# A change to a kernel

A Trainium2 kernel in raw Bass. Each change is traced through the code before it is run; then its result is given, and at the end why.

## The inputs

From the reference program:

~~~python
kernel_name = 'mk_seq_preln_d1_jaxref_r8_e315f4'
~~~

The reference program's inputs, by name, type and shape:

~~~text
L0_attn_x: float32 [1, 2048, 128]
L0_attn_W_in: float32 [576, 128]
L0_attn_dw_weight: float32 [256, 4]
L0_attn_dw_bias: float32 [256]
L0_attn_W_bc: float32 [4096, 256]
L0_attn_W_out: float32 [128, 256]
L0_attn_skip: float32 [256]
L0_attn_A_log: float32 [32, 32]
L0_attn_dt_bias: float32 [32]
L0_ffn_W1: float32 [512, 128]
L0_ffn_b1: float32 [512]
L0_ffn_W2: float32 [128, 512]
L0_ffn_b2: float32 [128]
L0_ffn_scale: float32 []
~~~

## The kernel

This version passes the check below. Parts that the changes do not touch are left out, as marked.

~~~python
from contextlib import ExitStack
import numpy as np
import concourse.bass as bass
from concourse import mybir
F32 = mybir.dt.float32
BF16 = mybir.dt.bfloat16
ALU = mybir.AluOpType
ACT = mybir.ActivationFunctionType
P = 128
T = 2048
DM = 128
DI = 256
NH = 32
NS = 32
DH = DI // NH
KC = 4
FF = 512
L = 32
TB = 256
NB = T // TB
CH = TB // L
G = NH // 4
GC = G * CH
HG = GC // 2
TT = T // P
NQ = 4
U = G * TB
LN_EPS = 1e-5
NORM_EPS = 1e-8
DT_MIN, DT_MAX, K_MAX = 1e-4, 0.1, 0.5
FG = 4
FT = T // FG
def mixer_kernel(nc, a):
    with ExitStack() as ctx:
        def sb(name, shape, dt=F32):
            return ctx.enter_context(nc.sbuf_tensor(name, shape, dt))
        def sem(name):
            return ctx.enter_context(nc.semaphore(name))
        w_in = sb("w_in", [P, 2 * DI + 2 * NH])
        w_bc = sb("w_bc", [P, 2, NQ * NH * NS])
        w_out = sb("w_out", [P, 2, DM])
        conv_w = sb("conv_w", [P, 2, KC])
        conv_b = sb("conv_b", [P, 2])
        skip = sb("skip", [P, 2])
        dt_bias = sb("dt_bias", [P, NH])
        sel3 = sb("sel3", [3 * NH, NH * NS], BF16)
        coef = sb("coef", [P, NH * NS])
        a_ch = sb("a_ch", [P, G])
        band = sb("band", [P, 60])
        ident = sb("ident", [P, P])
        causal = sb("causal", [P, L])
        one = sb("one", [P, 1])
        junk = sb("junk", [P, 1])
        a_exp = sb("a_exp", [P, NS])
        ln_stats = sb("ln_stats", [P, TT, 6])
        ln_mv = sb("ln_mv", [P, TT, 2])
        ln_rstd = sb("ln_rstd", [P, TT])
        xnT = sb("xnT", [P, T])
        x1 = xnT[:, :].rearrange("p (i d) -> p i d", d=DM)
        x4 = sb("x4", [P, TB])
        xt = sb("xt", [P, 2, DM])
        raw = sb("raw", [P, NQ, GC, L])
        x4b = sb("x4b", [3 * NH, TB], BF16)
        rt = sb("rt", [P, TB])
        rt3_all = sb("rt3", [P, NQ, TB], BF16)
        rt3 = rt3_all[0:3 * NH]
# ... lines 67 to 71 left out
        Z = sb("Z", [P, 2, GC, L + 1])
        S = sb("S", [P, 2, GC, L + 1])
        E = sb("E", [P, 2, GC, L])
        C = sb("C", [P, 2, GC, L])
        VR = sb("VR", [P, 2, TB + KC - 1])
        V = sb("V", [P, 2, TB])
        GS = sb("GS", [P, 2, TB])
        YG = sb("YG", [P, 2, TB])
# ... lines 80 to 82 left out
        VT = E[:, 1, GC - 16:, :].rearrange("p (a c) l -> p a c l", a=2)
# ... lines 84 to 91 left out
        conv = raw_flat[:, 1, 1408:1920].rearrange("p (h t) -> p h t", h=2)
        kin = raw_flat[:, 2, 0:1024].rearrange("p (c k g d) -> p c k g d", c=CH, k=2, g=G)
        hist = raw_flat[:, 3, 0:1024].rearrange("p (c k g d) -> p c k g d", c=CH, k=2, g=G)
        st = [carry] + [hist[:, c] for c in range(1, CH)] + [carry]
        GM = raw[:, 0]
        ET = raw[:, 0:2]
        sq = C[:, 0].rearrange("p a b -> p (a b)").rearrange("p (k c) -> p k c", k=2)
        xT4 = raw[:, 0].rearrange("p a b -> p (a b)")
        xres = raw[:, 2].rearrange("p a b -> p (a b)")
        xsplit = [raw[:, 1].rearrange("p a b -> p (a b)").bitcast(BF16)[:, T * k:T * k + T] for k in range(2)]
        xsplit.append(raw[:, 3].rearrange("p a b -> p (a b)").bitcast(BF16)[:, 0:T])
        xin = E[:, 0].rearrange("p a b -> p (a b)").rearrange("p (i d) -> p i d", d=DM)
        par = C[:, :].rearrange("p a b c -> p (a b c)")[:, 0:TT * 4 * NH].rearrange("p (i k h) -> p i k h", k=4, h=NH)
        tmpf = C[:, :].rearrange("p a b c -> p (a b c)")[:, 2048:4096].rearrange("p (k i h) -> p k i h", k=4, h=NH)
# ... lines 106 to 110 left out
        scale = wv[:, 1156:1157]
# ... lines 112 to 116 left out
        ps = ctx.enter_context(nc.psum_tensor("ps", [P, 8, 512], F32))
        psf = ps[:, :, :].rearrange("p b c -> p (b c)")
        def slot(gh):
            return psf[:, 1024 * gh:1024 * gh + 1024]
        def slot3(gh):
            return slot(gh).rearrange("p (a l) -> p a l", l=L)
        head_loaded = sem("head_loaded")
# ... lines 124 to 131 left out
        x4_ready = sem("x4_ready")
# ... lines 133 to 147 left out
        vt_ready = sem("vt_ready")
        w_mm = sem("w_mm")
        sq_ready = sem("sq_ready")
        raw_ready = sem("raw_ready")
        nrm_mm = sem("nrm_mm")
        preload = sem("preload")
        root = sem("root")
        rt_step = sem("rt_step")
        rt3_ready = sem("rt3_ready")
        r_mm = sem("r_mm")
        normed = sem("normed")
        ec = sem("ec")
        ec_pool = sem("ec_pool")
        et_ready = sem("et_ready")
        psi_ready = sem("psi_ready")
        ub_zero = sem("ub_zero")
# ... lines 164 to 184 left out
        o_mm = sem("o_mm")
        o_step = sem("o_step")
        stored = sem("stored")
        REC = 2 * 2 * L
        EC = 22
        EC_OF = {(i, gh): i + 11 * gh for i in range(1, 12) for gh in range(2)}
        RT = 15
        ORDER = tuple((q, gh) for gh in range(2) for q in range(4))
        SLOT = (3, 0, 1, 0, 1, 0, 1, 0)
        AFTER = (0, 0, 0, 2, 3, 4, 5, 6)
        PRO_XN = 2 * TT + 2 + 1
        PRO_EXP = 2 * TT + 2 + TT + 3
        PRO_PAR = PRO_EXP + 21
        PRO_SPLIT = PRO_PAR + 4
        PRO_ACT = 1 + 4 + 3 + 4
        FV_XN = 4 + TT
        block = ctx.enter_context(nc.Block())
        head = [(w_in, a["w_in"]), (ident, a["ident"]), (coef, a["sel"]), (a_ch, a["A_ch"]), (conv_w, a["conv_w"]),
                (conv_b, a["conv_b"]), (skip, a["skip"])]
        rest = [(band, a["band"]), (causal, a["causal"]), (w_out, a["w_out"])]
        NHEAD = len(head) + 5
        NREST = len(rest) + 2
        @block.sync
        def _(sp):
# ... lines 209 to 215 left out
            for half in range(2):
                sp.dma_start(w_bc[:, half, :], a["w_bc"][half]).then_inc(w_loaded, 16)
            for dst, src in rest:
                full = dst[:, :] if len(dst.shape) == 2 else dst[:, :, :]
# ... lines 220 to 226 left out
            for k in range(3):
                if k == 0:
                    sp.wait_ge(pro, PRO_SPLIT)
                sp.dma_start(a["x4b"][NH * k:NH * k + NH, :], xsplit[k][0:NH, :]).then_inc(x4_stored, 16)
            sp.wait_ge(x4_stored, 64)
            x4b_blocks = a["x4b"].rearrange("p (b t) -> b p t", t=TB)
            def block_rows(b):
                sp.dma_start(x4[:, :], x4_blocks[b]).then_inc(x4_ready, 16)
                sp.dma_start(x4b[:, :], x4b_blocks[b]).then_inc(x4_ready, 16)
                sp.wait_ge(x_loaded, 16)
                sp.wait_ge(x1_ready, b + 1)
                sp.dma_start(xt[:, :, :], xtiles[b]).then_inc(xt_loaded, 16)
            block_rows(0)
            with sp.Fori(1, NB) as b:
                sp.wait_ge(x4_stored, 64)
                sp.wait_ge(rt_step, RT * b)
                block_rows(b)
            sp.wait_ge(w_mm, 8 * NB)
# ... lines 245 to 247 left out
            sp.dma_start(b1, a["b1"]).then_inc(ffn_w, 16)
            sp.dma_start(scale, a["scale"].partition_broadcast(P)).then_inc(ffn_w, 16)
            sp.wait_ge(fv, FV_XN)
            sp.dma_start(lt[0:1, :].rearrange("o (t d) -> o t d", d=DM), xn2[1:17, 0, :]).then_inc(lt_moved, 16)
# ... lines 252 to 257 left out
        def _(pe):
            def d_rows(b):
                pe.wait_ge(x4_ready, 32 * b + 32)
                pe.wait_ge(normed, 8 * b)
                for gh in range(2):
                    for g4 in range(4):
                        g = 4 * gh + g4
                        mm = pe.matmul(slot(gh)[:, TB * g4:TB * g4 + TB], coef[:, P * g:P * g + P], x4[:, :],
                                       start=True, stop=True)
                    mm.then_inc(coef_mm, 1)
            def dt_rows(b):
                for gh in range(2):
                    pe.wait_ge(d_out, 2 * b + gh + 1)
                    for g4 in range(4):
                        g = 4 * gh + g4
                        mm = pe.matmul(slot(gh)[:, TB * g4:TB * g4 + TB], sel3[:, P * g:P * g + P], x4b[:, :],
                                       start=True, stop=True)
                    mm.then_inc(coef_mm, 1)
            def value_gate(b, k):
                if k or isinstance(b, int) and b == 0:
                    pe.wait_ge(gm_ready, 8 * b)
                else:
                    pe.wait_ge(normed, 8 * b - 7)
                for half in range(2):
                    col = DI * k + P * half
                    mm = pe.matmul(ps[:, 6 + k, TB * half:TB * half + TB], w_in[:, col:col + P],
                                   xnT[:, bass.ts(b, TB)], start=True, stop=True)
                mm.then_inc(val_mm, 1)
            def scale(b, k):
                q, gh = ORDER[k]
                if k in (0, 2):
                    pe.wait_ge(rt3_ready, 8 * b + 2 * k + 4)
                    pe.wait_ge(rt_step, RT * b + (8 if k == 0 else RT))
                if k == 0:
                    pe.wait_ge(gate_ready, b + 1)
                if k in (1, 2):
                    pe.wait_ge(raw_ready, 8 * b + 6 + k)
                if AFTER[k]:
                    pe.wait_ge(normed, 8 * b + AFTER[k])
                for g4 in range(4):
                    g = 4 * gh + g4
                    mm = pe.matmul(slot(SLOT[k])[:, TB * g4:TB * g4 + TB], sel3[:, P * g:P * g + P], rt3[:, q, :],
                                   start=True, stop=True)
                mm.then_inc(r_mm, 1)
            def bc_and_scales(b, between):
                def products(k):
                    q, gh = k // 2, k % 2
                    if k >= 2:
                        pe.wait_ge(raw_ready, 8 * b + k - 1)
                    for g4 in range(4):
                        col = (q * G + 4 * gh + g4) * P
                        for half in range(2):
                            mm = pe.matmul(slot(gh)[:, TB * g4:TB * g4 + TB], w_bc[:, half, col:col + P],
                                           V[:, half, :], start=(half == 0), stop=(half == 1))
                    mm.then_inc(w_mm, 1)
                def sums(k):
                    q, gh = k // 2, k % 2
                    pe.wait_ge(sq_ready, 8 * b + k + 1)
                    if k == 0:
                        pe.wait_ge(yg_step, 3 * b)
                    for g4 in range(4):
                        g = 4 * gh + g4
                        mm = pe.matmul(ps[32 * q:32 * q + 32, 4, 0:TB], band[:, 28 - 4 * g:60 - 4 * g],
                                       sq[:, k % 2, TB * g4:TB * g4 + TB], start=(g == 0), stop=(g == G - 1))
                    mm.then_inc(nrm_mm, 1)
                pe.wait_ge(v_ready, 2 * b + 2)
                pe.wait_ge(coef_used, 10 * b + 10)
                for k in range(8):
                    products(k)
                    if k in between:
                        between[k]()
                    if k >= 1:
                        sums(k - 1)
                    if k == 6:
                        scale(b, 0)
                scale(b, 1)
                sums(7)
                for k in range(2, 4):
                    scale(b, k)
            def scores(b, gh, between={}):
                nxt = b + 2 if not isinstance(b, int) or b + 1 < NB else NB
                pe.wait_ge(ec, EC * b + 11 * gh + 11)
                pe.wait_ge(ec_pool, 6 * b + 3 * gh + 3)
                pe.wait_ge(kraw_ready, 2 * b + gh + 1)
                if gh == 0:
                    pe.wait_ge(normed, 8 * b + 1)
                    pe.wait_ge(x1_ready, b + 1)
                    pe.wait_ge(vr_ready, nxt)
                    pe.wait_ge(gate_ready, b + 1)
                else:
                    pe.wait_ge(gm_ready, 8 * b + 4)
                pe.sem_inc(begun, 1)
                for m in range(HG // 4):
                    if m in between:
                        between[m](b + 1)
                    for r in range(4):
                        for comp in range(2):
                            for j in range(4):
                                bank = (j + r) % 4
                                gc = HG * gh + (HG // 4) * bank + m
                                rows = slice(32 * j, 32 * j + 32)
                                mm = pe.matmul(ps[rows, 4 + bank, L * m:L * m + L], E[rows, comp, gc, :],
                                               C[rows, comp, gc, :], start=(comp == 0), stop=(comp == 1))
                mm.then_inc(g_mm, 1)
            def chunk_inputs(b, gh):
                pe.wait_ge(et_ready, 4 * b + 2 * gh + 2)
                pe.wait_ge(ub_ready, 32 * b + 32)
                if gh == 0:
                    pe.wait_ge(root, 2 * b + 2)
                else:
                    pe.wait_ge(gm_ready, 8 * b + 4)
                pe.sem_inc(begun, 1)
                for c in range(CH):
                    for comp in range(2):
                        for g4 in range(4):
                            gc = (4 * gh + g4) * CH + c
                            col = 4 * DH * (2 * c + comp)
                            mm = pe.matmul(ps[32 * g4:32 * g4 + 32, 4, col:col + 4 * DH], ET[:, comp, gc, :],
                                           ub[:, gc, :], start=True, stop=True)
                mm.then_inc(k_mm, 1)
            def outputs(b):
                pe.wait_ge(gm_ready, 8 * b + 8)
                for c in range(CH):
                    pe.wait_ge(vb_ready, 32 * b + 4 * c + 5)
                    for g in range(G):
                        gc = g * CH + c
                        out = ps[32 * (g % 4):32 * (g % 4) + 32, 4, (g // 4) * TB + c * L:(g // 4) * TB + c * L + L]
                        pe.matmul(out, ub[:, gc, :], GM[:, gc, :], start=True, stop=False)
                        pe.matmul(out, vb[:, c % 2, 0, g, :], C[:, 0, gc, :], start=False, stop=False)
                        mm = pe.matmul(out, vb[:, c % 2, 1, g, :], C[:, 1, gc, :], start=False, stop=True)
                    mm.then_inc(y_mm, 1)
            def projection(b):
                pe.wait_ge(yg_step, 3 * b + 3)
                for i in range(2):
                    for half in range(2):
                        mm = pe.matmul(ps[:, 5, DM * i:DM * i + DM], YG[:, half, P * i:P * i + P], w_out[:, half, :],
                                       start=(half == 0), stop=(half == 1))
                mm.then_inc(out_mm, 1)
            pe.wait_ge(head_loaded, 16 * NHEAD)
            for i in range(TT):
                pe.wait_ge(pro, PRO_XN + i)
                pe.transpose(psf[:, DM * i:DM * i + DM], xin[:, i, :], ident[:, :]).then_inc(pro_pe, 1)
            for i in range(TT):
                pe.wait_ge(pro_act, 1 + i // 4 + 1)
                mm = pe.matmul(psf[:, 2048 + 64 * i:2048 + 64 * i + 64], xnT[:, P * i:P * i + P],
                               w_in[:, 2 * DI:], start=True, stop=True)
            mm.then_inc(pro_pe, 1)
            pe.wait_ge(pro, PRO_PAR)
            for i in range(TT):
                mm = pe.transpose(psf[:, P * i:P * i + P], par[:, i].rearrange("p k h -> p (k h)"), ident[:, :])
            mm.then_inc(pro_pe, 1)
            pe.wait_ge(pro_act, PRO_ACT)
            def early(b):
                chunk_inputs(b, 0)
                for k in range(4, 6):
                    scale(b, k)
                value_gate(b + 1, 0)
            def last_scales(b):
                for k in range(6, 8):
                    scale(b - 1, k)
            d_rows(0)
            dt_rows(0)
            value_gate(0, 0)
            pe.wait_ge(w_loaded, 16 * NREST)
            bc_and_scales(0, {0: lambda: value_gate(0, 1)})
            early(0)
            with pe.Fori(1, NB - 1) as b:
                scores(b - 1, 0, {2: last_scales, 4: d_rows, 6: dt_rows})
                chunk_inputs(b - 1, 1)
                scores(b - 1, 1)
                outputs(b - 1)
                bc_and_scales(b, {0: lambda: value_gate(b, 1), 1: lambda: projection(b - 1)})
                early(b)
            scores(NB - 2, 0, {2: last_scales, 4: d_rows, 6: dt_rows})
            chunk_inputs(NB - 2, 1)
            scores(NB - 2, 1)
            outputs(NB - 2)
            bc_and_scales(NB - 1, {0: lambda: value_gate(NB - 1, 1), 1: lambda: projection(NB - 2)})
            chunk_inputs(NB - 1, 0)
            for k in range(4, 6):
                scale(NB - 1, k)
            scores(NB - 1, 0, {2: last_scales})
            chunk_inputs(NB - 1, 1)
            scores(NB - 1, 1)
# ... lines 442 to 448 left out
            def token(t, lo=0, n=DM, step=1):
                return lt[0:1, (t - 1) * DM + lo:(t - 1) * DM + lo + (n - 1) * step + 1:step]
            for r in range(4):
                pe.matmul(ps[:, 4, DM * r:DM * r + DM], token(2 + 2 * r), token(1 + 2 * r), start=True, stop=True)
            for q in range(4):
                for r in range(4):
                    mm = pe.matmul(ps[:, 5, DM * q + 32 * r:DM * q + 32 * r + 32], token(10 + 2 * r),
                                   token(9 + 2 * r, q, 32, 4), start=True, stop=True)
            mm.then_inc(fp, 1)
            def hidden(f):
                for hb in range(4):
                    pe.wait_ge(fa, f + 2)
                    pe.wait_ge(fv, FV_XN + 3)
                    k = 4 * f + hb
                    if k >= 2:
                        pe.wait_ge(h_ready, k - 1)
                    pe.matmul(ps[:, 6 + k % 2, :], w1[:, P * hb:P * hb + P], xn2T[:, FT * f:FT * f + FT],
                              start=True, stop=True).then_inc(h_mm, 1)
            def back(f):
                pe.wait_ge(h_ready, 4 * f + 4)
                if f >= 2:
                    pe.wait_ge(o_step, 2 * f - 3)
                for i in range(4):
                    for hb in range(4):
                        mm = pe.matmul(ps[:, 4 + f % 2, DM * i:DM * i + DM], hT[:, f % 2, hb, P * i:P * i + P],
                                       w2[:, hb, :], start=(hb == 0), stop=(hb == 3))
                mm.then_inc(o_mm, 1)
            hidden(0)
            for f in range(FG):
# ... lines 478 to 481 left out
        def _(act):
            def d_copies(b):
                for gh in range(2):
                    act.wait_ge(coef_mm, 4 * b + gh + 1)
                    if gh == 0:
                        act.wait_ge(rec_a, REC * b)
                    act.activation(bt[:, HG * gh:HG * gh + HG, 1:], slot3(gh), ACT.Copy).then_inc(d_out, 1)
            def inverse_products(b):
                act.wait_ge(pd_ready, b + 1)
                act.activation(bt[:, :, 1:], pd[:, :, 1:], ACT.Ln).then_inc(ln_ready, 1)
                act.wait_ge(ln_ready, b + 1)
                act.activation(pi[:, :, 1:], bt[:, :, 1:], ACT.Exp, scale=-1.0).then_inc(pi_ready, 1)
            def values(b, gh, j):
                if gh == 0 and j == 0:
                    act.wait_ge(ub_zero, 1)
                    act.wait_ge(vt_ready, b + 1)
                for g4 in range(4):
                    gc = (4 * gh + g4) * CH
                    act.activation(ub[32 * j:32 * j + 32, gc:gc + CH, DH * j:DH * j + DH],
                                   VT[32 * g4:32 * g4 + 32, gh, :, DH * j:DH * j + DH],
                                   ACT.Copy).then_inc(ub_ready, 1)
            def values_out(b):
                act.wait_ge(val_mm, 2 * b + 1)
                act.wait_ge(tail_ready, b + 1)
                if not isinstance(b, int):
                    act.wait_ge(rt_step, RT * b)
                act.activation(VR[:, :, KC - 1:], ps[:, 6, :].rearrange("p (h t) -> p h t", h=2),
                               ACT.Copy).then_inc(vr_ready, 1)
            def front(b):
                act.wait_ge(conv_step, 8 * b + 8)
                if not isinstance(b, int):
                    act.wait_ge(yg_step, 3 * b - 1)
                for half in range(2):
                    act.activation(V[:, half, :], conv[:, half, :], ACT.Silu,
                                   bias=conv_b[:, half:half + 1]).then_inc(v_ready, 1)
                for k in range(8):
                    q, gh = k // 2, k % 2
                    act.wait_ge(w_mm, 8 * b + k + 1)
                    if k >= 2:
                        act.wait_ge(nrm_mm, 8 * b + k - 1)
                    if k == 2:
                        act.wait_ge(st_ready, 16 * b + 1)
                    act.activation(sq[:, k % 2, :], slot(gh), ACT.Square).then_inc(sq_ready, 1)
                    act.activation(raw[:, q, HG * gh:HG * gh + HG, :], slot3(gh), ACT.Copy).then_inc(raw_ready, 1)
                    if k == 1:
                        act.activation(junk[:, :], one[:, :], ACT.Sqrt).then_inc(preload, 1)
                    if k == 0:
                        act.wait_ge(val_mm, 2 * b + 2)
                        act.wait_ge(yg_step, 3 * b)
                        act.activation(GS[:, :, :], ps[:, 7, :].rearrange("p (h t) -> p h t", h=2),
                                       ACT.Silu).then_inc(gate_ready, 1)
                    values(b, k // 4, k % 4)
                    if k == 3:
                        roots(b, 0)
                    if k == 5:
                        scale_moves(b, 0)
                roots(b, 1)
                scale_moves(b, 1)
            def roots(b, part):
                act.wait_ge(nrm_mm, 8 * b + 4 * part + 4)
                rows = slice(64 * part, 64 * part + 64)
                act.activation(rt[rows, :], ps[rows, 4, 0:TB], ACT.Sqrt).then_inc(root, 1)
            def scale_moves(b, part):
                for k, src in enumerate((rt_hi, rt_mid)):
                    act.wait_ge(rt_step, RT * b + 8 * part + (4, 6)[k] - part)
                    for q in (2 * part, 2 * part + 1):
                        act.activation(rt3[NH * k:NH * k + NH, q, :], src[NH * q:NH * q + NH, :],
                                       ACT.Copy).then_inc(rt3_ready, 1)
            def input_copy(b, gh):
                act.wait_ge(k_mm, 2 * b + gh + 1)
                act.wait_ge(ec, EC * b + 11 * gh + 11)
                act.activation(kraw[gh], ps[:, 4, :].rearrange("p (a m) -> p a m", m=4 * DH),
                               ACT.Copy).then_inc(kraw_ready, 1)
            def input_moves(b, gh):
                act.wait_ge(kraw_ready, 2 * b + gh + 1)
                for j in range(4):
                    for g4 in range(4):
                        act.activation(kin[32 * j:32 * j + 32, :, :, 4 * gh + g4, :].rearrange("p c k d -> p (c k) d"),
                                       kraw[gh][32 * g4:32 * g4 + 32, :, DH * j:DH * j + DH],
                                       ACT.Copy).then_inc(kin_ready, 1)
            def spread_states(b):
                act.activation(junk[:, :], one[:, :], ACT.Silu).then_inc(preload, 1)
                for c in range(CH):
                    act.wait_ge(st_ready, 16 * b + 2 * c + 1)
                    if c >= 2:
                        act.wait_ge(y_mm, 8 * b + c - 1)
                    for j in range(4):
                        rows = slice(32 * j, 32 * j + 32)
                        act.activation(vb[rows, c % 2, :, :, DH * j:DH * j + DH], st[c][rows],
                                       ACT.Copy).then_inc(vb_ready, 1)
            act.wait_ge(pro, 2 * TT + 1)
            act.activation(ln_rstd[:, :], ln_mv[:, :, 1], ACT.Sqrt).then_inc(pro_act, 1)
            for k in range(4):
                act.wait_ge(pro_pe, 4 * k + 4)
                act.activation(xnT[:, 512 * k:512 * k + 512], ps[:, k, :], ACT.Copy).then_inc(pro_act, 1)
            act.wait_ge(head_loaded, 16 * NHEAD)
            act.wait_ge(pro, PRO_EXP)
            act.activation(tmpf[:, 0:2], tmpf[:, 2:4], ACT.Exp).then_inc(pro_act, 1)
            act.activation(a_exp[:, :], a_exp[:, :], ACT.Exp).then_inc(pro_act, 1)
            act.activation(a_ch[:, :], a_ch[:, :], ACT.Exp).then_inc(pro_act, 1)
            act.wait_ge(pro_pe, TT + 2)
            for k in range(4):
                act.activation(xT4[:, 512 * k:512 * k + 512], ps[:, k, :], ACT.Copy).then_inc(pro_act, 1)
            d_copies(0)
            inverse_products(0)
# ... lines 587 to 615 left out
            def sums(b, gh):
                r = slice(HG * gh, HG * gh + HG)
                pool.wait_ge(ec, EC * b + 11 * gh + 4)
                pool.tensor_tensor(E[:, 1, r], C[:, 0, r], E[:, 1, r], ALU.subtract).then_inc(ec_pool, 1)
                pool.wait_ge(ec, EC * b + 11 * gh + 5)
                pool.tensor_tensor(E[:, 0, r], E[:, 0, r], C[:, 1, r], ALU.subtract).then_inc(ec_pool, 1)
                pool.wait_ge(ec, EC * b + 11 * gh + 9)
                pool.tensor_tensor(C[:, 0, r], C[:, 0, r], pd[:, r, 0:L], ALU.add).then_inc(ec_pool, 1)
# ... lines 624 to 658 left out
        def _(dve):
            def input_moves(b):
                dve.wait_ge(kraw_ready, 2 * b + 2)
                for j in range(4):
                    for g4 in range(4):
                        dve.tensor_copy(kin[32 * j:32 * j + 32, :, :, 4 + g4, :].rearrange("p c k d -> p (c k) d"),
                                        kraw[1][32 * g4:32 * g4 + 32, :, DH * j:DH * j + DH]).then_inc(kin_ready, 1)
            def coefficients(b, mask=lambda b: None):
# ... lines 667 to 684 left out
                dve.scalar_tensor_tensor(out=pi[:, :, 1:], in0=bt[:, :, 1:], scalar=2.0, in1=pi[:, :, 1:],
                                         op0=ALU.subtract, op1=ALU.mult, reverse0=True).then_inc(newton, 1)
                dve.wait_ge(newton, 2 * b + 2)
                for gh in range(2):
                    r = slice(HG * gh, HG * gh + HG)
                    dve.tensor_tensor(bt[:, r, 1:], slot3(gh), pi[:, r, 1:], ALU.mult).then_inc(coef_used, 1)
            def recursion(b, between):
                dve.wait_ge(coef_used, 10 * b + 10)
                for k in range(L):
                    if k in between:
                        between[k](b)
                    for i, (coefs, src, dst) in enumerate(((alpha[:, :, k], S[:, :, :, k], Z),
# ... lines 697 to 704 left out
                        for gh in range(2):
                            r = slice(HG * gh, HG * gh + HG)
                            dve.wait_ge(rec_m, REC * b + n + gh + 1)
                            dve.tensor_tensor(dst[:, :, r, k + 1], dst[:, :, r, k], rec_t[:, gh],
                                              ALU.add if i else ALU.subtract).then_inc(rec_a, 1)
            def convolution(b):
                dve.wait_ge(vr_ready, b + 1)
# ... lines 712 to 716 left out
                for k in range(1, KC):
                    for half in range(2):
                        dve.wait_ge(conv_step, 8 * b + 2 * (k - 1) + half + 1)
                        dve.scalar_tensor_tensor(out=conv[:, half, :], in0=VR[:, half, k:k + TB],
                                                 scalar=conv_w[:, half, k:k + 1], in1=conv[:, half, :],
                                                 op0=ALU.mult, op1=ALU.add).then_inc(conv_step, 1)
                dve.wait_ge(conv_step, 8 * b + 8)
                dve.tensor_copy(VR[:, :, 0:KC - 1], VR[:, :, TB:]).then_inc(tail_ready, 1)
            def turn_values(b):
                dve.wait_ge(v_ready, 2 * b + 2)
                dve.transpose(VT[:, :].rearrange("p a b c -> p (a b c)"),
                              V[:, :, :].rearrange("p a b -> p (a b)")).then_inc(vt_ready, 1)
            def row_scales(b, part):
                dve.wait_ge(root, 2 * b + part + 1)
                rows = slice(64 * part, 64 * part + 64)
                n = RT * b + 8 * part
                dve.tensor_scalar(rt[rows, :], rt[rows, :], NORM_EPS, None, ALU.add).then_inc(rt_step, 1)
                dve.wait_ge(rt_step, n + 1)
                dve.reciprocal(rt[rows, :], rt[rows, :]).then_inc(rt_step, 1)
                dve.wait_ge(rt_step, n + 2)
                if part == 0:
                    dve.wait_ge(x4_ready, 32 * b + 32)
                    dve.tensor_tensor(rt[rows, :], rt[rows, :], x4[rows, :], ALU.mult).then_inc(rt_step, 1)
                    dve.wait_ge(rt_step, n + 3)
                    dve.wait_ge(tail_ready, b + 2)
                    dve.wait_ge(st_ready, 16 * b + 1)
                n += 3 - part
                dve.tensor_copy(rt_hi[rows], rt[rows, :]).then_inc(rt_step, 1)
                dve.wait_ge(rt_step, n + 1)
                dve.tensor_tensor(rt[rows, :], rt[rows, :], rt_hi[rows], ALU.subtract).then_inc(rt_step, 1)
                dve.wait_ge(rt_step, n + 2)
                dve.tensor_copy(rt_mid[rows], rt[rows, :]).then_inc(rt_step, 1)
                dve.wait_ge(rt_step, n + 3)
                for q in (2 * part, 2 * part + 1):
                    qr = slice(NH * q, NH * q + NH)
                    dve.tensor_tensor(rt3[2 * NH:3 * NH, q, :], rt[qr, :], rt_mid[qr], ALU.subtract).then_inc(rt_step, 1)
            def normed_slots(b, k0, k1):
                for k in range(k0, k1):
                    q, gh = ORDER[k]
                    r = slice(HG * gh, HG * gh + HG)
                    dve.wait_ge(r_mm, 8 * b + k + 1)
                    dve.tensor_tensor(raw[:, q, r], raw[:, q, r], slot3(SLOT[k]), ALU.mult).then_inc(normed, 1)
            def stepper(b, gh):
                def step(out, x, y, op=ALU.mult, after=0):
                    if after:
                        dve.wait_ge(ec, EC * b + EC_OF[after, gh])
                    dve.tensor_tensor(out, x, y, op).then_inc(ec, 1)
                return step
            def b_operand(b, gh):
# ... lines 766 to 771 left out
                normed_slots(b, 4 * gh, 4 * gh + 1)
                dve.wait_ge(normed, 8 * b + 4 * gh + 1)
                step(bz, bz, pd[:, r, 0:L])
                step(E[:, 1, r], bz, S[:, 0, r, 0:L], after=1)
                step(E[:, 0, r], bz, S[:, 1, r, 0:L])
                normed_slots(b, 4 * gh + 1, 4 * gh + 2)
                dve.wait_ge(normed, 8 * b + 4 * gh + 2)
                step(C[:, 0, r], bx, Z[:, 0, r, 1:])
                step(C[:, 1, r], bx, Z[:, 1, r, 1:])
            def turn_b(b, gh):
                r = slice(HG * gh, HG * gh + HG)
                for comp in (1, 0):
                    dve.wait_ge(ec, EC * b + EC_OF[5, gh])
                    dve.wait_ge(ec_pool, 6 * b + 3 * gh + 2 - comp)
                    dve.transpose(ET[:, comp, r].rearrange("p a l -> p (a l)"),
                                  E[:, comp, r].rearrange("p a l -> p (a l)")).then_inc(et_ready, 1)
# ... lines 788 to 806 left out
            def operands(b):
                b_operand(b, 0)
                row_scales(b, 1)
                turn_b(b, 0)
                c_operand(b, 0)
                b_operand(b, 1)
                c_operand(b, 1)
                turn_b(b, 1)
            def mask_scores(b, gh):
                dve.wait_ge(g_mm, 2 * b + gh + 1)
                for i in range(4):
                    gc = HG * gh + 8 * i
                    dve.tensor_tensor(GM[:, gc:gc + 8, :], ps[:, 4 + i, 0:256].rearrange("p (a l) -> p a l", l=L),
                                      causal[:, :].unsqueeze(1).broadcast_to([P, 8, L]), ALU.mult).then_inc(gm_ready, 1)
            def gated(b):
                dve.wait_ge(y_mm, 8 * b + 8)
                for half in range(2):
                    dve.scalar_tensor_tensor(out=YG[:, half, :], in0=V[:, half, :], scalar=skip[:, half:half + 1],
                                             in1=ps[:, 4, TB * half:TB * half + TB], op0=ALU.mult,
                                             op1=ALU.add).then_inc(yg_step, 1)
                dve.wait_ge(yg_step, 3 * b + 2)
                dve.tensor_tensor(YG[:, :, :], YG[:, :, :], GS[:, :, :], ALU.mult).then_inc(yg_step, 1)
            def residual(b):
                dve.wait_ge(out_mm, b + 1)
                dve.wait_ge(xt_loaded, 16 * b + 16)
                dve.tensor_tensor(xnT[:, bass.ts(b, TB)], ps[:, 5, 0:TB], xt[:, :, :].rearrange("p i d -> p (i d)"),
                                  ALU.add).then_inc(x1_ready, 1)
            count = [0]
            def link(ins):
                count[0] += 1
                ins.then_inc(pro, 1)
                dve.wait_ge(pro, count[0])
            dve.wait_ge(x_loaded, 16)
            for i in range(TT):
                dve.bn_stats(ln_stats[:, i, :], xin[:, i, :]).then_inc(pro, 1)
            for i in range(TT):
                dve.wait_ge(pro, i + 1)
                dve.bn_aggr(ln_mv[:, i, :], ln_stats[:, i, :]).then_inc(pro, 1)
            count[0] = 2 * TT
            dve.wait_ge(pro, 2 * TT)
            link(dve.tensor_scalar(ln_mv[:, :, 1], ln_mv[:, :, 1], LN_EPS, None, ALU.add))
            dve.wait_ge(pro_act, 1)
# ... lines 849 to 854 left out
            dve.wait_ge(pro, count[0])
            dve.wait_ge(pro_pe, TT + 1)
            pp = psf[:, 2048:3072].rearrange("p (i k h) -> p i k h", k=2, h=NH)
            dtb = dt_bias[:, :].unsqueeze(1).broadcast_to([P, TT, NH])
# ... lines 859 to 879 left out
            link(dve.tensor_scalar(w, w, 1.0, None, ALU.add))
            link(dve.reciprocal(w, w))
            link(dve.tensor_tensor(w, w, dt, ALU.mult))
            link(dve.tensor_scalar(cc, w, K_MAX, 1.0, ALU.mult, ALU.add))
            dve.wait_ge(pro_act, 1 + 4 + 3)
            link(dve.tensor_copy(sel3[:, :], coef[0:96, :]))
            link(dve.memset(coef[0:64, :], 0.0))
            rows = slice(64, 96)
            link(dve.tensor_tensor(coef[rows, :].rearrange("p (h n) -> p h n", n=NS),
                                   coef[rows, :].rearrange("p (h n) -> p h n", n=NS),
                                   a_exp[rows, :].unsqueeze(1).broadcast_to([32, NH, NS]), ALU.mult))
            assert count[0] == PRO_PAR, (count[0], PRO_PAR)
            dve.wait_ge(pro_act, PRO_ACT)
# ... lines 893 to 896 left out
            dve.wait_ge(zeroed, 7)
            dve.tensor_copy(VR[:, :, 0:KC - 1], VR[:, :, 0:KC - 1]).then_inc(tail_ready, 1)
            dve.sem_inc(x1_ready, 1)
            own = {7: convolution, 24: turn_values, 31: lambda b: row_scales(b, 0)}
# ... lines 901 to 919 left out
            for i in range(TT):
                dve.wait_ge(pro, PRO_SPLIT + i + 1)
                dve.bn_aggr(ln_mv[:, i, :], ln_stats[:, i, :]).then_inc(pro, 1)
            dve.wait_ge(pro, PRO_SPLIT + 2 * TT)
            dve.tensor_scalar(ln_mv[:, :, 1], ln_mv[:, :, 1], LN_EPS, None, ALU.add).then_inc(fv, 2)
            dve.wait_ge(fa, 1)
# ... lines 926 to 930 left out
            dve.wait_ge(ffn_w, 16 * 5)
            dve.wait_ge(fp, TT + 1)
            dve.scalar_tensor_tensor(out=w1, in0=ps[:, 4, :], scalar=scale, in1=w1, op0=ALU.mult,
                                     op1=ALU.add).then_inc(fv, 1)
# ... lines 935 to 942 left out
_SHAPES = {"x": (T, DM), "w_in": (DM, 2 * DI + 2 * NH), "w_bc": (2, P, NQ * NH * NS), "w_out": (P, 2, DM),
# ... lines 944 to 946 left out
def kernel(**inputs):
# ... lines 948 to 954 left out
    def halves(v):
        return v.reshape((2, P) + v.shape[1:]).swapaxes(0, 1)
    rows = _np.arange(P)
# ... lines 958 to 973 left out
    for name, shape in _SHAPES.items():
# ... lines 975 to 977 left out
        args[name] = nc.dram_tensor(f"in_{name}", shape, F32, kind="ExternalInput").ap()
    args["x4"] = nc.dram_tensor("x4_scratch", (P, T), F32, kind="Internal").ap()
    args["x4b"] = nc.dram_tensor("x4b_scratch", (3 * NH, T), BF16, kind="Internal").ap()
    args["y"] = nc.dram_tensor("out_y", (T, DM), F32, kind="ExternalOutput").ap()
# ... lines 982 to 985 left out
~~~

## The check

Each version is built for the chip and then run in the instruction-level simulator with its race detector on. The run must end, and the outputs must be finite and agree with the reference within bounds. A version can fail by a data race, a semaphore race, a deadlock, NaN or inf, wrong values, a read of memory that it has not written, or a refusal by the build. The simulator fills memory that was never written with NaN and refuses most reads of bytes that still belong to an earlier tile.

## Change 1, to the kernel above

~~~diff
--- before.py
+++ after.py
@@ -44,6 +44,7 @@
         skip = sb("skip", [P, 2])
         dt_bias = sb("dt_bias", [P, NH])
         sel3 = sb("sel3", [3 * NH, NH * NS], BF16)
+        sel_in = sb("sel_in", [3 * NH, DI], BF16)
         coef = sb("coef", [P, NH * NS])
         a_ch = sb("a_ch", [P, G])
         band = sb("band", [P, 60])
@@ -52,7 +53,6 @@
         one = sb("one", [P, 1])
         junk = sb("junk", [P, 1])
         a_exp = sb("a_exp", [P, NS])
-        ln_stats = sb("ln_stats", [P, TT, 6])
         ln_mv = sb("ln_mv", [P, TT, 2])
         ln_rstd = sb("ln_rstd", [P, TT])
         xnT = sb("xnT", [P, T])
@@ -96,6 +96,8 @@
         GM = raw[:, 0]
         ET = raw[:, 0:2]
         sq = C[:, 0].rearrange("p a b -> p (a b)").rearrange("p (k c) -> p k c", k=2)
+        VD = E[:, 1, GC - 32:GC - 16, :].rearrange("p a l -> p (a l)")
+        ln_stats = VR[:, 0, KC - 1:KC - 1 + TT * 6].rearrange("p (i s) -> p i s", s=6)
         xT4 = raw[:, 0].rearrange("p a b -> p (a b)")
         xres = raw[:, 2].rearrange("p a b -> p (a b)")
         xsplit = [raw[:, 1].rearrange("p a b -> p (a b)").bitcast(BF16)[:, T * k:T * k + T] for k in range(2)]
@@ -154,6 +156,8 @@
         root = sem("root")
         rt_step = sem("rt_step")
         rt3_ready = sem("rt3_ready")
+        dtv_mm = sem("dtv_mm")
+        dtv_used = sem("dtv_used")
         r_mm = sem("r_mm")
         normed = sem("normed")
         ec = sem("ec")
@@ -188,13 +192,13 @@
         REC = 2 * 2 * L
         EC = 22
         EC_OF = {(i, gh): i + 11 * gh for i in range(1, 12) for gh in range(2)}
-        RT = 15
+        RT = 14
         ORDER = tuple((q, gh) for gh in range(2) for q in range(4))
-        SLOT = (3, 0, 1, 0, 1, 0, 1, 0)
-        AFTER = (0, 0, 0, 2, 3, 4, 5, 6)
+        SLOT = (3, 3, 0, 1, 0, 1, 0, 1)
+        AFTER = (0, 1, 0, 0, 3, 4, 5, 6)
         PRO_XN = 2 * TT + 2 + 1
         PRO_EXP = 2 * TT + 2 + TT + 3
-        PRO_PAR = PRO_EXP + 21
+        PRO_PAR = PRO_EXP + 22
         PRO_SPLIT = PRO_PAR + 4
         PRO_ACT = 1 + 4 + 3 + 4
         FV_XN = 4 + TT
@@ -277,7 +281,7 @@
                 if k or isinstance(b, int) and b == 0:
                     pe.wait_ge(gm_ready, 8 * b)
                 else:
-                    pe.wait_ge(normed, 8 * b - 7)
+                    pe.wait_ge(normed, 8 * b - 6)
                 for half in range(2):
                     col = DI * k + P * half
                     mm = pe.matmul(ps[:, 6 + k, TB * half:TB * half + TB], w_in[:, col:col + P],
@@ -285,40 +289,43 @@
                 mm.then_inc(val_mm, 1)
             def scale(b, k):
                 q, gh = ORDER[k]
-                if k in (0, 2):
-                    pe.wait_ge(rt3_ready, 8 * b + 2 * k + 4)
-                    pe.wait_ge(rt_step, RT * b + (8 if k == 0 else RT))
+                if k in (0, 4):
+                    pe.wait_ge(rt3_ready, 8 * b + k + 4)
+                    pe.wait_ge(rt_step, RT * b + (7 if k == 0 else RT))
                 if k == 0:
                     pe.wait_ge(gate_ready, b + 1)
-                if k in (1, 2):
-                    pe.wait_ge(raw_ready, 8 * b + 6 + k)
+                    pe.wait_ge(dtv_used, b + 1)
+                if k in (2, 3):
+                    pe.wait_ge(raw_ready, 8 * b + 5 + k)
                 if AFTER[k]:
                     pe.wait_ge(normed, 8 * b + AFTER[k])
                 for g4 in range(4):
-                    g = 4 * gh + g4
-                    mm = pe.matmul(slot(SLOT[k])[:, TB * g4:TB * g4 + TB], sel3[:, P * g:P * g + P], rt3[:, q, :],
+                    rows = P * (4 * (q % 2) + g4)
+                    mm = pe.matmul(slot(SLOT[k])[:, TB * g4:TB * g4 + TB], sel3[:, rows:rows + P],
+                                   rt3[:, 2 * gh + q // 2, :],
                                    start=True, stop=True)
                 mm.then_inc(r_mm, 1)
             def bc_and_scales(b, between):
                 def products(k):
-                    q, gh = k // 2, k % 2
+                    gh, q = k // 4, k % 4
                     if k >= 2:
                         pe.wait_ge(raw_ready, 8 * b + k - 1)
                     for g4 in range(4):
                         col = (q * G + 4 * gh + g4) * P
                         for half in range(2):
-                            mm = pe.matmul(slot(gh)[:, TB * g4:TB * g4 + TB], w_bc[:, half, col:col + P],
+                            mm = pe.matmul(slot(k % 2)[:, TB * g4:TB * g4 + TB], w_bc[:, half, col:col + P],
                                            V[:, half, :], start=(half == 0), stop=(half == 1))
                     mm.then_inc(w_mm, 1)
                 def sums(k):
-                    q, gh = k // 2, k % 2
+                    gh, q = k // 4, k % 4
                     pe.wait_ge(sq_ready, 8 * b + k + 1)
                     if k == 0:
                         pe.wait_ge(yg_step, 3 * b)
+                    quadrant = 32 * (2 * gh + q // 2)
                     for g4 in range(4):
-                        g = 4 * gh + g4
-                        mm = pe.matmul(ps[32 * q:32 * q + 32, 4, 0:TB], band[:, 28 - 4 * g:60 - 4 * g],
-                                       sq[:, k % 2, TB * g4:TB * g4 + TB], start=(g == 0), stop=(g == G - 1))
+                        row = 16 * (q % 2) + 4 * g4
+                        mm = pe.matmul(ps[quadrant:quadrant + 32, 4, 0:TB], band[:, 28 - row:60 - row],
+                                       sq[:, k % 2, TB * g4:TB * g4 + TB], start=(row == 0), stop=(row == 28))
                     mm.then_inc(nrm_mm, 1)
                 pe.wait_ge(v_ready, 2 * b + 2)
                 pe.wait_ge(coef_used, 10 * b + 10)
@@ -326,11 +333,14 @@
                     products(k)
                     if k in between:
                         between[k]()
-                    if k >= 1:
+                    if k not in (0, 4):
                         sums(k - 1)
+                    if k == 3:
+                        sums(3)
+                    if k == 5:
+                        scale(b, 0)
                     if k == 6:
-                        scale(b, 0)
-                scale(b, 1)
+                        scale(b, 1)
                 sums(7)
                 for k in range(2, 4):
                     scale(b, k)
@@ -340,7 +350,7 @@
                 pe.wait_ge(ec_pool, 6 * b + 3 * gh + 3)
                 pe.wait_ge(kraw_ready, 2 * b + gh + 1)
                 if gh == 0:
-                    pe.wait_ge(normed, 8 * b + 1)
+                    pe.wait_ge(normed, 8 * b + 2)
                     pe.wait_ge(x1_ready, b + 1)
                     pe.wait_ge(vr_ready, nxt)
                     pe.wait_ge(gate_ready, b + 1)
@@ -386,6 +396,11 @@
                         pe.matmul(out, vb[:, c % 2, 0, g, :], C[:, 0, gc, :], start=False, stop=False)
                         mm = pe.matmul(out, vb[:, c % 2, 1, g, :], C[:, 1, gc, :], start=False, stop=True)
                     mm.then_inc(y_mm, 1)
+            def dt_inner(b):
+                for half in range(2):
+                    mm = pe.matmul(ps[:, 6, TB * half:TB * half + TB], sel_in[:, P * half:P * half + P], x4b[:, :],
+                                   start=True, stop=True)
+                mm.then_inc(dtv_mm, 1)
             def projection(b):
                 pe.wait_ge(yg_step, 3 * b + 3)
                 for i in range(2):
@@ -419,20 +434,23 @@
             dt_rows(0)
             value_gate(0, 0)
             pe.wait_ge(w_loaded, 16 * NREST)
-            bc_and_scales(0, {0: lambda: value_gate(0, 1)})
+            bc_and_scales(0, {0: lambda: (dt_inner(0), value_gate(0, 1))})
             early(0)
             with pe.Fori(1, NB - 1) as b:
-                scores(b - 1, 0, {2: last_scales, 4: d_rows, 6: dt_rows})
+                scores(b - 1, 0, {4: last_scales, 6: d_rows})
+                dt_rows(b)
                 chunk_inputs(b - 1, 1)
                 scores(b - 1, 1)
                 outputs(b - 1)
-                bc_and_scales(b, {0: lambda: value_gate(b, 1), 1: lambda: projection(b - 1)})
+                bc_and_scales(b, {0: lambda: (dt_inner(b), value_gate(b, 1)), 1: lambda: projection(b - 1)})
                 early(b)
-            scores(NB - 2, 0, {2: last_scales, 4: d_rows, 6: dt_rows})
+            scores(NB - 2, 0, {4: last_scales, 6: d_rows})
+            dt_rows(NB - 1)
             chunk_inputs(NB - 2, 1)
             scores(NB - 2, 1)
             outputs(NB - 2)
-            bc_and_scales(NB - 1, {0: lambda: value_gate(NB - 1, 1), 1: lambda: projection(NB - 2)})
+            bc_and_scales(NB - 1, {0: lambda: (dt_inner(NB - 1), value_gate(NB - 1, 1)),
+                                   1: lambda: projection(NB - 2)})
             chunk_inputs(NB - 1, 0)
             for k in range(4, 6):
                 scale(NB - 1, k)
@@ -515,14 +533,14 @@
                     act.activation(V[:, half, :], conv[:, half, :], ACT.Silu,
                                    bias=conv_b[:, half:half + 1]).then_inc(v_ready, 1)
                 for k in range(8):
-                    q, gh = k // 2, k % 2
+                    gh, q = k // 4, k % 4
                     act.wait_ge(w_mm, 8 * b + k + 1)
                     if k >= 2:
                         act.wait_ge(nrm_mm, 8 * b + k - 1)
-                    if k == 2:
+                    if k == 1:
                         act.wait_ge(st_ready, 16 * b + 1)
-                    act.activation(sq[:, k % 2, :], slot(gh), ACT.Square).then_inc(sq_ready, 1)
-                    act.activation(raw[:, q, HG * gh:HG * gh + HG, :], slot3(gh), ACT.Copy).then_inc(raw_ready, 1)
+                    act.activation(sq[:, k % 2, :], slot(k % 2), ACT.Square).then_inc(sq_ready, 1)
+                    act.activation(raw[:, q, HG * gh:HG * gh + HG, :], slot3(k % 2), ACT.Copy).then_inc(raw_ready, 1)
                     if k == 1:
                         act.activation(junk[:, :], one[:, :], ACT.Sqrt).then_inc(preload, 1)
                     if k == 0:
@@ -533,7 +551,7 @@
                     values(b, k // 4, k % 4)
                     if k == 3:
                         roots(b, 0)
-                    if k == 5:
+                    if k == 4:
                         scale_moves(b, 0)
                 roots(b, 1)
                 scale_moves(b, 1)
@@ -543,7 +561,7 @@
                 act.activation(rt[rows, :], ps[rows, 4, 0:TB], ACT.Sqrt).then_inc(root, 1)
             def scale_moves(b, part):
                 for k, src in enumerate((rt_hi, rt_mid)):
-                    act.wait_ge(rt_step, RT * b + 8 * part + (4, 6)[k] - part)
+                    act.wait_ge(rt_step, RT * b + 7 * part + (3, 5)[k])
                     for q in (2 * part, 2 * part + 1):
                         act.activation(rt3[NH * k:NH * k + NH, q, :], src[NH * q:NH * q + NH, :],
                                        ACT.Copy).then_inc(rt3_ready, 1)
@@ -724,23 +742,23 @@
                 dve.tensor_copy(VR[:, :, 0:KC - 1], VR[:, :, TB:]).then_inc(tail_ready, 1)
             def turn_values(b):
                 dve.wait_ge(v_ready, 2 * b + 2)
-                dve.transpose(VT[:, :].rearrange("p a b c -> p (a b c)"),
-                              V[:, :, :].rearrange("p a b -> p (a b)")).then_inc(vt_ready, 1)
+                dve.wait_ge(dtv_mm, b + 1)
+                dve.tensor_tensor(VD, V[:, :, :].rearrange("p a b -> p (a b)"), ps[:, 6, :],
+                                  ALU.mult).then_inc(dtv_used, 1)
+                dve.wait_ge(dtv_used, b + 1)
+                dve.transpose(VT[:, :].rearrange("p a b c -> p (a b c)"), VD).then_inc(vt_ready, 1)
             def row_scales(b, part):
                 dve.wait_ge(root, 2 * b + part + 1)
                 rows = slice(64 * part, 64 * part + 64)
-                n = RT * b + 8 * part
+                n = RT * b + 7 * part
                 dve.tensor_scalar(rt[rows, :], rt[rows, :], NORM_EPS, None, ALU.add).then_inc(rt_step, 1)
                 dve.wait_ge(rt_step, n + 1)
                 dve.reciprocal(rt[rows, :], rt[rows, :]).then_inc(rt_step, 1)
                 dve.wait_ge(rt_step, n + 2)
                 if part == 0:
-                    dve.wait_ge(x4_ready, 32 * b + 32)
-                    dve.tensor_tensor(rt[rows, :], rt[rows, :], x4[rows, :], ALU.mult).then_inc(rt_step, 1)
-                    dve.wait_ge(rt_step, n + 3)
                     dve.wait_ge(tail_ready, b + 2)
                     dve.wait_ge(st_ready, 16 * b + 1)
-                n += 3 - part
+                n += 2
                 dve.tensor_copy(rt_hi[rows], rt[rows, :]).then_inc(rt_step, 1)
                 dve.wait_ge(rt_step, n + 1)
                 dve.tensor_tensor(rt[rows, :], rt[rows, :], rt_hi[rows], ALU.subtract).then_inc(rt_step, 1)
@@ -883,6 +901,8 @@
             link(dve.tensor_scalar(cc, w, K_MAX, 1.0, ALU.mult, ALU.add))
             dve.wait_ge(pro_act, 1 + 4 + 3)
             link(dve.tensor_copy(sel3[:, :], coef[0:96, :]))
+            link(dve.tensor_copy(sel_in[:, :].rearrange("p (h d) -> p h d", d=DH),
+                                 coef[0:96, :].rearrange("p (h n) -> p h n", n=NS)[:, :, 0:DH]))
             link(dve.memset(coef[0:64, :], 0.0))
             rows = slice(64, 96)
             link(dve.tensor_tensor(coef[rows, :].rearrange("p (h n) -> p h n", n=NS),
~~~

### Trace

1. The hunks, in order.
 - `sel_in` [96,256] BF16 is added. `ln_stats` moves into `VR[:,0,3:99]`. `VD` is `E[:,1,32:48]`.
 - Semaphores `dtv_mm` and `dtv_used` are added.
 - RT goes 15→14, SLOT and AFTER are new, and PRO_PAR is +1.
 - `value_gate` waits `normed 8b-6`.
 - `scale`, `products` and `sums` go gh-major, with a new rt row layout.
 - In `bc_and_scales`, sums(3) is pulled forward, scale 0 sits at k=5 and scale 1 at k=6.
 - `scores` waits `normed 8b+2`. `dt_inner` writes bank 6. `dt_rows` moves after scores.
 - ACT `front` uses `slot(k % 2)`, and its `st_ready` wait and `scale_moves` come earlier.
 - `turn_values` multiplies V by bank 6. `row_scales` drops the x4 product. The prologue copies `sel_in`.

2. Do the rt counts agree? Each part now does add, reciprocal, hi, subtract, mid and two lows: 7, so 14 per block. `scale_moves` waits 7*part+3 and 7*part+5, which are hi and mid. `rt3_ready` rises 4 per part, and scales 0 and 4 wait 8b+4 and 8b+8. For b=0 these are 4 and 8, for b=3 28 and 32, for b=7 60 and 64. They agree. PRO_PAR has exactly one more `link`.

3. Does the row layout match? For gh=1, q=3, g4=2 the sum goes to quadrant 96, row 16+8=24. `scale` reads `rt3[:,3]` with `sel3` block 4+2=6, whose heads start at row 24. They match. Over a pair of k the group starts at row 0 and stops at row 28, one start per quadrant. ACT's roots(b,0) reads bank 4 rows 0..63 after `nrm_mm 8b+4`, while sums(4) writes quadrant 64. The Trainium skill's page on PSUM says different quadrants of one bank do not collide.

4. Bank 6 under `dt_inner(b)`. `values_out` read it before `vr_ready`, then came convolution, `v_ready` and PE's wait `v_ready 2b+2`. The masks of block b-1 read it before `gm_ready 8b`, which outputs(b-1) waited for. DVE reads it after `dtv_mm b+1`, and scale 0 overwrites it only after `dtv_used b+1`. value_gate(b,1) uses bank 7. The bank is ordered. The operands are legal too: `VD` takes one SBUF and one PSUM input.

5. x4b and sel_in. SP reloads x4b for block b after `rt_step 14b`, and row_scales of b-1 follows turn_values, which waits `dtv_mm`, so dt_inner has read it. `sel_in` is written before `coef[0:64]` is cleared, both linked. Its columns 8h..8h+7 come from head h's first eight selector columns. PRO_PAR orders PE behind it.

6. ln_stats in VR. It occupies 96 columns from column 3. Its first readers finish before count 2*TT of `pro`, and `values_out(0)` comes after much of the prologue. The memset counted by `zeroed` is in left-out lines, so its extent stays open. VD spans gc 32..47 and VT gc 48..63, which are disjoint, and `dtv_used` orders the transpose.

7. Slot reuse. Scale 1 into slot 3 waits `normed 8b+1`. Scale 2 into slot 0 waits `raw_ready 8b+7`, the copy of k=6. Scale 3 waits 8b+8. Scales 4 to 7 wait for the same slot's previous `normed`, 3 to 6. value_gate(b+1,0) waits 8b+2, the second use of slot 3. All are ordered.

8. Can PE and ACT lock at the new places? PE k=3 does products(3), sums(2), sums(3), and the last needs `sq_ready 8b+4`. ACT k=3 needs `w_mm 8b+4` and `nrm_mm 8b+2`, both earlier. PE k=5 puts scale 0 after sums(4). Its needs come from ACT k=4 and DVE row_scales(b,0), and ACT k=4 needs only `w_mm 8b+5`. No cycle is visible here.

9. What does moving scale 1 release? Before, PE issued products(7), sums(6), scale 0, scale 1, sums(7). Now at k=6 it issues products(6), sums(5), scale 1, and only then products(7) and sums(6). `r_mm 8b+2` therefore no longer says that sums(6) has read its squares.

10. Who uses those squares? `sq = C[:, 0]` viewed as two halves of 1024, so `sq[:, 0]` is C[:,0], gc 0..31. ACT at k=6 writes it once `w_mm 8b+7` and `nrm_mm 8b+5` hold. For b=0 these are 7 and 5, both possible before scale 1 ends. PE's sums(6) reads it after `sq_ready 8b+7`.

11. DVE in `b_operand(b, 0)` runs `normed_slots(b, 1, 2)`, which waits `r_mm 8b+2`, then waits `normed 8b+2`, then `step(C[:, 0, r], bx, Z[:, 0, r, 1:])` with r = 0..31. That writes the same 1024 elements. Does another wait order it? The other printed waits since the recursion are r_mm 8b+1, normed 8b+1 and `ec` after=1, and none depends on Square(6) or sums(6). row_scales(b,1), whose `root 2b+2` would imply `nrm_mm 8b+8`, comes after `b_operand(b, 0)`.

12. Could the left-out lines of b_operand hold the guard? They stand before `normed_slots(b, 0, 1)`. A wait there for sums(6) could never be met: PE issues sums(6) after scale 1, and scale 1 waits `normed 8b+1`, which DVE raises only after those lines. A guard there would turn the race into a deadlock. As printed, it is a race between DVE and ACT (write against write) and between DVE and PE (write against read).

13. Does the same hit gh=1? There C[:,0,32:] is written after `r_mm 8b+6`, past sums(7), so that half is ordered. C[:,1] does not overlap `sq`.

14. Forecast. The counts and layouts hold. The fault met first is the DVE write of C[:,0,0:32] in block 0, unordered with ACT's Square(6) and PE's sums(6). Timing may keep the values right, since two E products come first, but nothing in the semaphores orders the accesses. A data race is expected. Deadlock is the weaker alternative.

Verdict before the run: it fails with a data race (chance of passing: 9 in 100).

### Result

The version failed with a data race.

~~~text
RaceCondition: Single-core race (core 0)
WRITE(C) without proper synchronization with prior op READ(C) which is PE instruction #167, but this WRITE is only synchronized with PE instructions through #158.
Prior Instruction I-359 :  PE Matmult wait:S[sq_ready]>=7 out=[dt.float32@ps_set+395264:[[4096, 32], [1, 256]]] in=[dt.float32@C_set:[[4096, 128], [1, 256]], dt.float32@band_set+28:[[60, 128], [1, 32]]] start_tensor_calc=True stop_tensor_calc=False tile_size=(128, 32) tile_position=(0, 96) 
Current Instruction I-5209 : DVE TensorTensor wait:S[normed]>=2 out=[dt.float32@C_set:[[4096, 128], [1, 1024]]] in=[dt.float32@raw_set+2048:[[8192, 128], [1, 1024]], dt.float32@Z_set+1:[[4224, 128], [33, 32], [1, 32]]] op=AluOpType.mult  update:S[ec]++1
~~~

## Trying a fix

Steps 9 to 11 found this fault. PE instruction #167 is the read of `C` by `sums(6)` (`sq_ready` >= 7); the DVE write behind `normed` >= 2 knows PE only through #158. A repair must place `sums(6)` before the `r_mm` increment of `scale(b, 1)`; moving that call to k == 7 does so.

~~~diff
--- before.py
+++ after.py
@@ -340,5 +340,5 @@
                     if k == 5:
                         scale(b, 0)
-                    if k == 6:
+                    if k == 7:
                         scale(b, 1)
                 sums(7)
~~~

At k == 7 PE issues `sums(6)` before scale 1, so `r_mm` 8b+2 covers its read and, through `sq_ready`, ACT's Square(6). `sums(7)` reads the other half, written only after `r_mm` 8b+6. Scale 1 still waits `normed` 8b+1 and now has fewer instructions behind it, so no new lock appears. Counts and space stay the same. The risk is a second fault behind this one, in left-out aliases or in the moved `ln_stats`. Chance of passing: 83 in 100.

The patched version passed the check.

The pass confirms that scale 1 after `sums(6)` closes the race; it was not run on a chip. The patch cures the fault, giving up scale 1's place before `products(7)` and `sums(6)`. A DVE wait for `nrm_mm` 8b+7 before that step would keep it (untested). So "A repair must place `sums(6)` before the `r_mm` increment" is too strict: that is one way to order the read. In the forecast, "written only after `r_mm` 8b+6" is false of every writer: ACT's Square(7) writes that half earlier; it holds for the printed `b_operand` write.

## Why change 1 failed

The rule, from the Trainium skill's architecture page, is that engines are ordered only by semaphores. In the first kernel `scale(b, 1)` stood after the loop, so `sums(6)` preceded it and its increment covered the read. A chip has the same gap: DVE could overwrite squares before they are summed. Whether timing hits it is not run.

The trace in hindsight. The forecast was right. Steps 9 to 11 decided it, and the patched version passes.

Step 9 is false in "Before, PE issued products(7), sums(6), scale 0, scale 1, sums(7)": scale 0 stood at `k == 6`, before `products(7)`. `sums(6)` did precede scale 1, so the finding holds.

Step 8 is false in "ACT k=4 needs only `w_mm 8b+5`": it also waits `nrm_mm` 8b+3, raised by `sums(2)` at PE k=3, and, in `scale_moves(b, 0)`, `rt_step` 14b+3 and 14b+5 from DVE `row_scales(b, 0)`; none of these needs scale 0, so no cycle follows.

Step 12 reasons about left-out `b_operand` lines; the result confirms that no guard covers this read. Step 6 leaves the extent of the `zeroed` memset open, and the pass shows no fault there without showing the extent. The ACT write pair of steps 12 and 14 is not named by the message.

To carry over. When a matmul group is issued earlier on PE, list every buffer whose reuse was covered by that group's semaphore, and check that each earlier access to it is still covered by the increment, or by another wait before the reuse.
